# Rescheduling the attention RMS-norm side stages and moving their inverse root to Scalar and Vector

A Trainium2 kernel in raw Bass, reviewed for correctness before it was run.

## The reference

~~~python
import numpy as np
import jax
import jax.numpy as jnp
def _softmax(x, axis=-1):
    return jax.nn.softmax(x, axis=axis)
def _gelu(x):
    return jax.nn.gelu(x, approximate=True)
def _silu(x):
    return jax.nn.silu(x)
def _sigmoid(x):
    return jax.nn.sigmoid(x)
def _layernorm(x, axis=-1, eps=1e-05):
    m = jnp.mean(x, axis=axis, keepdims=True)
    v = jnp.var(x, axis=axis, keepdims=True)
    return (x - m) / jnp.sqrt(v + eps)
def _scatter_add(tgt, idx, src, axis=0):
    return tgt.at[idx].add(src)
def _segment_sum(src, seg, n):
    return jax.ops.segment_sum(src, seg, n)
kernel_name = 'mk_hybrid_d1_jaxref_r8_5dcdee'
def setup_inputs(seed: int=0):
    np.random.seed(seed)
    _w = jnp.asarray
    def _L0_attn_a_setup():
        import jax, jax.numpy as jnp
        import numpy as np
        DIM = 128
        H = 16
        HD = DIM // H // 2
        LAMBDA_INIT = 0.8 - 0.6 * float(np.exp(-0.3 * 0))
        EPS = 1e-05
        def _rms_norm(x, w, eps):
            return x * jax.lax.rsqrt(jnp.mean(jnp.square(x), axis=-1, keepdims=True) + eps) * w
        key = jax.random.key(seed)
        ks = jax.random.split(key, 9)
        B, N = (4, 512)
        return {'x': jax.random.normal(ks[0], (B, N, DIM), jnp.float32), 'w_qkv': jax.random.normal(ks[1], (3 * DIM, DIM), jnp.float32) * 0.02, 'w_proj': jax.random.normal(ks[2], (DIM, DIM), jnp.float32) * 0.02, 'b_proj': jnp.zeros((DIM,), jnp.float32), 'lambda_q1': jax.random.normal(ks[3], (HD,), jnp.float32) * 0.1, 'lambda_k1': jax.random.normal(ks[4], (HD,), jnp.float32) * 0.1, 'lambda_q2': jax.random.normal(ks[5], (HD,), jnp.float32) * 0.1, 'lambda_k2': jax.random.normal(ks[6], (HD,), jnp.float32) * 0.1, 'sub_norm_w': jnp.ones((2 * HD,), jnp.float32)}
    _L0_attn_a_in = _L0_attn_a_setup()
    def _L0_attn_b_setup():
        import jax, jax.numpy as jnp
        import numpy as np
        HID = 128
        HEADS = 16
        HEAD_DIM = HID // HEADS
        key = jax.random.key(seed)
        ks = jax.random.split(key, 6)
        N, S = (4, 512)
        scale = 1.0 / np.sqrt(HID)
        return {'x': jax.random.normal(ks[0], (N, S, HID), dtype=jnp.float32), 'Wq': jax.random.normal(ks[1], (HID, HID), dtype=jnp.float32) * scale, 'Wk': jax.random.normal(ks[2], (HID, HID), dtype=jnp.float32) * scale, 'Wv': jax.random.normal(ks[3], (HID, HID), dtype=jnp.float32) * scale, 'Wo': jax.random.normal(ks[4], (HID, HID), dtype=jnp.float32) * scale, 'bo': jnp.zeros((HID,), dtype=jnp.float32)}
    _L0_attn_b_in = _L0_attn_b_setup()
    def _L0_ffn_setup():
        import jax, jax.numpy as jnp
        import numpy as np
        TOP_K = 8
        key = jax.random.key(seed)
        ks = jax.random.split(key, 6)
        B, S, D, F, E = (2, 128, 128, 64, 64)
        x = jax.random.normal(ks[0], (B, S, D), dtype=jnp.float32)
        centroids = jax.random.normal(ks[1], (E, D), dtype=jnp.float32) * 0.05
        expert_biases = jnp.zeros((E,), dtype=jnp.float32)
        Ws_up = jax.random.normal(ks[2], (D, F), dtype=jnp.float32) / np.sqrt(D)
        Ws_down = jax.random.normal(ks[3], (F, D), dtype=jnp.float32) / np.sqrt(F)
        W_up = jax.random.normal(ks[4], (E, D, F), dtype=jnp.float32) / np.sqrt(D)
        W_down = jax.random.normal(ks[5], (E, F, D), dtype=jnp.float32) / np.sqrt(F)
        return {'x': x, 'centroids': centroids, 'expert_biases': expert_biases, 'Ws_up': Ws_up, 'Ws_down': Ws_down, 'W_up': W_up, 'W_down': W_down}
    _L0_ffn_in = _L0_ffn_setup()
    _d = {'L0_attn_a_x': _L0_attn_a_in['x'], 'L0_attn_a_w_qkv': _L0_attn_a_in['w_qkv'], 'L0_attn_a_w_proj': _L0_attn_a_in['w_proj'], 'L0_attn_a_b_proj': _L0_attn_a_in['b_proj'], 'L0_attn_a_lambda_q1': _L0_attn_a_in['lambda_q1'], 'L0_attn_a_lambda_k1': _L0_attn_a_in['lambda_k1'], 'L0_attn_a_lambda_q2': _L0_attn_a_in['lambda_q2'], 'L0_attn_a_lambda_k2': _L0_attn_a_in['lambda_k2'], 'L0_attn_a_sub_norm_w': _L0_attn_a_in['sub_norm_w'], 'L0_attn_b_Wq': _L0_attn_b_in['Wq'], 'L0_attn_b_Wk': _L0_attn_b_in['Wk'], 'L0_attn_b_Wv': _L0_attn_b_in['Wv'], 'L0_attn_b_Wo': _L0_attn_b_in['Wo'], 'L0_attn_b_bo': _L0_attn_b_in['bo'], 'L0_ffn_centroids': _L0_ffn_in['centroids'], 'L0_ffn_expert_biases': _L0_ffn_in['expert_biases'], 'L0_ffn_Ws_up': _L0_ffn_in['Ws_up'], 'L0_ffn_Ws_down': _L0_ffn_in['Ws_down'], 'L0_ffn_W_up': _L0_ffn_in['W_up'], 'L0_ffn_W_down': _L0_ffn_in['W_down']}
    _x0 = _d['L0_attn_a_x']
    _d['L0_attn_a_x'] = jax.random.normal(jax.random.fold_in(jax.random.key(seed), 1), (2, 1024, 128), dtype=_x0.dtype)
    del _x0
    return _d
def reference(L0_attn_a_x, L0_attn_a_w_qkv, L0_attn_a_w_proj, L0_attn_a_b_proj, L0_attn_a_lambda_q1, L0_attn_a_lambda_k1, L0_attn_a_lambda_q2, L0_attn_a_lambda_k2, L0_attn_a_sub_norm_w, L0_attn_b_Wq, L0_attn_b_Wk, L0_attn_b_Wv, L0_attn_b_Wo, L0_attn_b_bo, L0_ffn_centroids, L0_ffn_expert_biases, L0_ffn_Ws_up, L0_ffn_Ws_down, L0_ffn_W_up, L0_ffn_W_down):
    def _L0_attn_a_ref(x, w_qkv, w_proj, b_proj, lambda_q1, lambda_k1, lambda_q2, lambda_k2, sub_norm_w):
        import jax, jax.numpy as jnp
        import numpy as np
        DIM = 128
        H = 16
        HD = DIM // H // 2
        LAMBDA_INIT = 0.8 - 0.6 * float(np.exp(-0.3 * 0))
        EPS = 1e-05
        def _rms_norm(x, w, eps):
            return x * jax.lax.rsqrt(jnp.mean(jnp.square(x), axis=-1, keepdims=True) + eps) * w
        B, N, C = x.shape
        scale = HD ** (-0.5)
        qkv = x @ w_qkv.T
        q, k, v = jnp.split(qkv, 3, axis=-1)
        q = q.reshape(B, N, H, 2, HD)
        k = k.reshape(B, N, H, 2, HD)
        v = v.reshape(B, N, H, 2 * HD)
        lam = jnp.exp(jnp.sum(lambda_q1 * lambda_k1)) - jnp.exp(jnp.sum(lambda_q2 * lambda_k2)) + LAMBDA_INIT
        def sdpa(qi, ki):
            s = jnp.einsum('bnhd,bmhd->bhnm', qi, ki) * scale
            p = jax.nn.softmax(s, axis=-1)
            return jnp.einsum('bhnm,bmhe->bhne', p, v)
        a1 = sdpa(q[:, :, :, 0], k[:, :, :, 0])
        a2 = sdpa(q[:, :, :, 1], k[:, :, :, 1])
        o = a1 - lam * a2
        o = _rms_norm(o, sub_norm_w, EPS) * (1.0 - LAMBDA_INIT)
        o = o.transpose(0, 2, 1, 3).reshape(B, N, C)
        return o @ w_proj.T + b_proj
    def _L0_attn_b_ref(x, Wq, Wk, Wv, Wo, bo):
        import jax, jax.numpy as jnp
        import numpy as np
        HID = 128
        HEADS = 16
        HEAD_DIM = HID // HEADS
        N, S, _ = x.shape
        q = (x @ Wq).reshape(N, S, HEADS, HEAD_DIM)
        k = (x @ Wk).reshape(N, S, HEADS, HEAD_DIM)
        v = (x @ Wv).reshape(N, S, HEADS, HEAD_DIM)
        q = jnp.swapaxes(q, 1, 2)
        k = jnp.swapaxes(k, 1, 2)
        v = jnp.swapaxes(v, 1, 2)
        energy = jnp.einsum('nahd,nbhd->nab', q, k)
        attention = jax.nn.softmax(energy / np.sqrt(HEAD_DIM), axis=2)
        out = jnp.einsum('nab,nbsd->nasd', attention, v)
        out = out.reshape(N, S, HID)
        return out @ Wo + bo
    def _L0_ffn_ref(x, centroids, expert_biases, Ws_up, Ws_down, W_up, W_down):
        import jax, jax.numpy as jnp
        import numpy as np
        TOP_K = 8
        B, S, D = x.shape
        E = centroids.shape[0]
        T = B * S
        xf = x.reshape(T, D)
        shared = jax.nn.silu(xf @ Ws_up) @ Ws_down
        aff = xf @ centroids.T
        biased = aff + expert_biases
        _, idx = jax.lax.top_k(biased, TOP_K)
        sel = jnp.take_along_axis(aff, idx, axis=1)
        w = jax.nn.sigmoid(sel)
        w = w / (jnp.sum(w, axis=-1, keepdims=True) + 1e-08)
        cw = jnp.zeros((T, E), dtype=x.dtype).at[jnp.arange(T)[:, None], idx].add(w)
        h = jax.nn.silu(jnp.einsum('td,edf->etf', xf, W_up))
        y = jnp.einsum('etf,efd->etd', h, W_down)
        routed = jnp.einsum('etd,te->td', y, cw)
        return (shared + routed).reshape(B, S, D)
    x = L0_attn_a_x
    x = x + _L0_attn_a_ref(_layernorm(x, axis=-1), L0_attn_a_w_qkv, L0_attn_a_w_proj, L0_attn_a_b_proj, L0_attn_a_lambda_q1, L0_attn_a_lambda_k1, L0_attn_a_lambda_q2, L0_attn_a_lambda_k2, L0_attn_a_sub_norm_w)
    x = x + _L0_ffn_ref(_layernorm(x, axis=-1), L0_ffn_centroids, L0_ffn_expert_biases, L0_ffn_Ws_up, L0_ffn_Ws_down, L0_ffn_W_up, L0_ffn_W_down)
    x = x + _L0_attn_b_ref(_layernorm(x, axis=-1), L0_attn_b_Wq, L0_attn_b_Wk, L0_attn_b_Wv, L0_attn_b_Wo, L0_attn_b_bo)
    x = x + _L0_ffn_ref(_layernorm(x, axis=-1), L0_ffn_centroids, L0_ffn_expert_biases, L0_ffn_Ws_up, L0_ffn_Ws_down, L0_ffn_W_up, L0_ffn_W_down)
    return x
_drawn_inputs = setup_inputs
def setup_inputs(seed=0):
    import zlib
    import numpy as np
    out = dict(_drawn_inputs(seed))
    spreads = {'L0_attn_a_b_proj': (0.0, 0.1),
     'L0_attn_a_sub_norm_w': (1.0, 0.2),
     'L0_attn_b_bo': (0.0, 0.1),
     'L0_ffn_expert_biases': (0.0, 0.1)}
    factors = {'L0_attn_a_lambda_q1': 8.0,
     'L0_attn_a_lambda_k1': 8.0,
     'L0_attn_a_lambda_q2': 8.0,
     'L0_attn_a_lambda_k2': 8.0}
    for name, (base, spread) in spreads.items():
        noise = np.random.default_rng([zlib.crc32(name.encode()), seed]).standard_normal(out[name].shape)
        drawn = base * np.exp(spread * noise) if base else spread * noise
        out[name] = jnp.asarray(drawn.astype(out[name].dtype))
    for name, factor in factors.items():
        out[name] = (out[name] * factor).astype(out[name].dtype)
    return out
~~~

## The kernel before

This version passed the check below.

Parts that the change does not touch are left out, as marked.

~~~python
from contextlib import ExitStack
import numpy as np
import concourse.bass as bass
from concourse import mybir
F32 = mybir.dt.float32
F32R = mybir.dt.float32r
BF16 = mybir.dt.bfloat16
ALU = mybir.AluOpType
ACT = mybir.ActivationFunctionType
AX_X = mybir.AxisListType.X
P = 128
BATCH, SEQ, DIM = 2, 1024, 128
NT = BATCH * SEQ // P
TB = SEQ // P
TOK = BATCH * SEQ
BANK = 512
NCH = TOK // BANK
LN_EPS = 1e-5
HEADS_A = 16
HD_A = DIM // HEADS_A // 2
SUBS = 2 * HEADS_A
R = 4
GPB = SUBS // R
NG = BATCH * GPB
VD = 2 * HD_A
SCALE_A = HD_A ** -0.5
LAMBDA_INIT = 0.8 - 0.6 * float(np.exp(-0.3 * 0))
EPS_A = 1e-5
Q_SLOTS = (0, 0, 0, 1, 1, 2)
K_SLOTS = (0, 1, 2, 0, 1, 0)
SHIFT_ROW = HD_A * len(Q_SLOTS)
STRIP = 32
QPG = 2 * TB
NQ = NG * QPG
LEAD = 20
BODY = 2 * QPG
HEAD_Q = 4
LOOPS = (NQ - BODY) // BODY
PRING = 4
HEADS_B = 16
HD_B = DIM // HEADS_B
SCALE_B = float(1.0 / np.sqrt(HD_B))
S0 = HEADS_B
S1 = SEQ // S0
E, F, TOPK = 64, 64, 8
PAIRS = E // 2
UNITS = PAIRS + 1
LAG = 4
HPLACES = LAG + 1
def max_pass_items():
    index = {}
    for g in range(-LEAD, NQ + 4):
        for key in quad_items(g):
            index[key] = len(index)
    return index
def quad_items(g):
    items = []
    if 0 <= g + LEAD < NQ:
        items.append(("max", g + LEAD, 0))
    if (g + 3) % QPG == 0 and 0 <= (g + 3) // QPG < NG:
        items.append(("shift", (g + 3) // QPG))
    if g >= 10 and (g - 10) % TB == 0 and (g - 10) // TB < 2 * NG:
        items.append(("out", (g - 10) // TB // 2, (g - 10) // TB % 2))
    if 0 <= g + LEAD < NQ:
        items.append(("max", g + LEAD, 1))
    return items
ITEM = max_pass_items()
ITEMS_PER_BODY = 2 * BODY + 2 + 4
def ring_order(names):
    return {n: i for i, n in enumerate(names)}
A_ITEM = ring_order(["wT", "centT"] + [("xT", c) for c in range(NCH)] + [("va", c) for c in range(NCH)])
D_ITEM = ring_order([("qk", j, c) for c in range(NCH) for j in range(2)])
SIDE = {
    NQ - 19: [("rms_squares", 0)], NQ - 18: [("rms_scale", 0)],
    NQ - 14: [("heads_T", 0)], NQ - 13: [("proj", 0), ("stats", ("f", 0)), ("norm", ("f", 0))],
    NQ - 11: [("x_T", ("f", 0))], NQ - 9: [("affinity", 0), ("top", 0)], NQ - 8: [("sum", 0)], NQ - 5: [("gate_T", 0)],
    (0, 3): [("rms_squares", 1)], (0, 4): [("heads_T", 1), ("rms_scale", 1)],
    (0, 6): [("proj", 1)], (0, 7): [("stats", ("f", 1))],
    (0, 9): [("norm", ("f", 1))], (0, 12): [("x_T", ("f", 1))], (0, 15): [("affinity", 1)], (0, 17): [("top", 1)],
    (0, 20): [("sum", 1)], (0, 24): [("gate_T", 1)],
}
for n in (1, 2, 4):
    SIDE.update({
        (n, 1): [("heads_T", n + 1)] if n < NCH else [],
        (n, 3): [("proj", n + 1)] if n < NCH else [],
        (n, 4): [("stats", ("f", n + 1))],
        (n, 6): [("norm", ("f", n + 1))],
        (n, 8): [("y_T", n - 1)],
        (n, 9): [("stats", ("b", n - 1))],
        (n, 10): [("x_T", ("f", n + 1))],
        (n, 11): [("norm", ("b", n - 1))],
        (n, 13): [("affinity", n + 1)], (n, 15): [("x_T", ("b", n - 1)), ("top", n + 1)],
        (n, 18): [("sum", n + 1)], (n, 22): [("gate_T", n + 1)],
    })
for n, b in ((2, 0), (4, 1)):
    SIDE.update({
# ... lines 97 to 100 left out
        (n + 1, 7): [("y_T", n)],
        (n + 1, 10): [("out_b", 2 * b)], (n + 1, 11): [("stats", ("f", 2 * b + NCH))],
        (n + 1, 12): [("out_b", 2 * b + 1)],
        (n + 1, 13): [("norm", ("f", 2 * b + NCH))],
        (n + 1, 15): [("x_T", ("f", 2 * b + NCH))] + ([("stats", ("b", 2))] if b == 0 else []),
        (n + 1, 17): [("norm", ("b", 2))] if b == 0 else [],
        (n + 1, 18): [("affinity", 2 * b + NCH)],
        (n + 1, 20): [("top", 2 * b + NCH)] + ([("x_T", ("b", 2))] if b == 0 else []),
        (n + 1, 22): [("sum", 2 * b + NCH)], (n + 1, 26): [("gate_T", 2 * b + NCH)],
    })
SIDE.update({
    (6, 1): [("stats", ("f", 7))], (6, 3): [("norm", ("f", 7))],
    (6, 6): [("x_T", ("f", 7))], (6, 8): [("y_T", 5)],
    (6, 10): [("affinity", 7)], (6, 12): [("top", 7)], (6, 15): [("sum", 7)], (6, 20): [("gate_T", 7)],
    (7, 8): [("y_T", 6)],
    (8, 0): [("y_T", 7)],
})
SIDE_STEPS = sorted([k for k in SIDE if isinstance(k, int)]) + sorted([k for k in SIDE if not isinstance(k, int)])
SIDE_ITEM = ring_order([st for k in SIDE_STEPS for st in SIDE[k] if st[0] in (
    "heads_T", "proj", "x_T", "affinity", "gate_T", "y_T", "gram", "gram_k", "q_k", "energy", "mix_T", "v_mix",
    "v_all", "out_b")])
LN = ring_order([st[1] for k in SIDE_STEPS for st in SIDE[k] if st[0] == "stats"])
TAIL_BANK, SIDE_BANK = 1, 7
DOWN_BANK = 6
def chunk_of(key):
    return key[1] % NCH
def hybrid_layer(nc, x, w_qkv, w_proj, b_proj, lam_q1, lam_k1, lam_q2, lam_k2, sub_w,
                 w_q, w_k, w_v, w_o, b_o, cent, e_bias, ws_up, ws_down, w_up, w_down, out):
    ctx = ExitStack()
    with ctx:
        used = {}
        def sb(name, shape, dt=F32, where=ctx):
            used[where] = used.get(where, 0) + int(np.prod(shape[1:])) * (2 if dt == BF16 else 4)
            return where.enter_context(nc.sbuf_tensor(name, shape, dt))
        def sem(name):
            return ctx.enter_context(nc.semaphore(name))
        X = sb("X", [P, NT, DIM])
        XC = sb("XC", [P, NT, DIM])
        SQ = sb("SQ", [P, NT, DIM])
        XT = sb("XT", [P, TOK])
        ln_s = sb("ln_s", [P, NT]); ln_m = sb("ln_m", [P, NT]); ln_v = sb("ln_v", [P, NT])
        ln_r = sb("ln_r", [P, NT]); ln_t = sb("ln_t", [P, NT])
        WUH = sb("WUH", [P, E * F], F32R); WUL = sb("WUL", [P, E * F], F32R)
        WDH = sb("WDH", [P, PAIRS * DIM], F32R); WDL = sb("WDL", [P, PAIRS * DIM], F32R)
        WSUH = sb("WSUH", [P, P], F32R); WSUL = sb("WSUL", [P, P], F32R)
        WSDH = sb("WSDH", [P, DIM], F32R); WSDL = sb("WSDL", [P, DIM], F32R)
        SEL = sb("SEL", [P, PAIRS * P], F32R)
        ident = sb("ident", [P, P]); identb = sb("identb", [P, P], BF16)
        WQKV = sb("WQKV", [P, 3, DIM]); WPRJ = sb("WPRJ", [P, DIM]); CENT = sb("CENT", [E, DIM])
        WT = sb("WT", [P, 4, DIM])
        CT = sb("CT", [P, E]); WVT = sb("WVT", [P, DIM])
        T8 = sb("T8", [P, HD_B]); H16 = sb("H16", [P, HEADS_B])
        BLK = sb("BLK", [P, DIM])
        WB = sb("WB", [P, 4, DIM])
        BPROJ = sb("BPROJ", [P, DIM]); BO = sb("BO", [P, DIM]); EBIAS = sb("EBIAS", [P, E])
        SUBW = sb("SUBW", [P, 2, VD])
        LAM = sb("LAM", [P, 4, HD_A]); lam_p = sb("lam_p", [P, 2, HD_A]); lam_s = sb("lam_s", [P, 2])
        ln_st = sb("ln_st", [P, 2, 4, 6]); ln_mv = sb("ln_mv", [P, 2, 4, 2]); ln_ve = sb("ln_ve", [P, 2, 4])
        ln_inv = sb("ln_inv", [P, 2, 4]); ln_tmp = sb("ln_tmp", [P, 2, 4])
        rms_r = sb("rms_r", [P, TB * GPB * 2])
        POWER = sb("POWER", [P, 1])
        top8 = sb("top8", [P, 4, TOPK]); wsum = sb("wsum", [P, 4]); wrec = sb("wrec", [P, 4])
        lam_e = sb("lam_e", [P, 2]); neg_lam = sb("neg_lam", [P, 1])
        VALL = XC[:].rearrange("p t c -> p (t c)").rearrange("p (g t v) -> p g t v", g=NG, t=TB)
        O = XT[:].rearrange("p (g t v) -> p g t v", g=NG, t=TB)
        kept = used[ctx]
        prep = ExitStack()
        RAWU = sb("RAWU", [P, E * F], where=prep); RAWD = sb("RAWD", [P, PAIRS * DIM], where=prep)
        PARTS = sb("PARTS", [P, 3, 2, TOK], BF16, where=prep)
        R1 = XC[:, 0:2 * BANK // DIM, :].rearrange("p t c -> p (t c)").rearrange("p (j n) -> p j n", j=2)
        SELF = SQ
        RAWSU = sb("RAWSU", [P, P], where=prep); RAWSD = sb("RAWSD", [P, DIM], where=prep)
        ZEROS = sb("ZEROS", [P, SEQ], BF16, where=prep); ONES = sb("ONES", [P, SEQ], BF16, where=prep)
        prep.close()
        attn = ExitStack()
        PR = sb("PR", [P, PRING, R, BANK], where=attn)
        KB = sb("KB", [P, 2, R, SEQ], BF16, where=attn)
        QB = sb("QB", [P, 2, SEQ], BF16, where=attn)
        VG = sb("VG", [P, 2, TB, 2, STRIP], where=attn)
        OTS = sb("OTS", [P, 2, BANK], where=attn)
        SHP = sb("SHP", [P, 2, 3 * R * TB], BF16, where=attn)
        SHT = sb("SHT", [3 * R * TB, 2, P], BF16, where=attn)
        ZERO = sb("ZERO", [P, R * TB], where=attn)
        front = used[attn]
        QA = sb("QA", [P, 2, R, SEQ], BF16, where=attn)
        KA = sb("KA", [P, 2, SEQ], BF16, where=attn)
        NEGMAX = sb("NEGMAX", [P, 2, R * TB], where=attn); SHR = sb("SHR", [P, R * TB], where=attn)
        RD = sb("RD", [P, 4 * R], where=attn); TM = sb("TM", [P, 4 * R, VD], where=attn)
        attn.close()
        SI = sb("SI", [P, 3, BANK]); HF = sb("HF", [P, HPLACES, BANK])
        HH = sb("HH", [P, HPLACES, BANK], F32R); HL = sb("HL", [P, HPLACES, BANK], F32R)
        YS = sb("YS", [P, BANK])
        GRAM = sb("GRAM", [P, BATCH, DIM]); GK = sb("GK", [P, BATCH, DIM])
        QK = sb("QK", [P, DIM]); QKR = sb("QKR", [P, HEADS_B])
        EN = sb("EN", [P, HEADS_B]); en_m = sb("en_m", [P, 1]); en_s = sb("en_s", [P, 1]); en_r = sb("en_r", [P, 1])
        MIXT = sb("MIXT", [P, DIM]); MIX = sb("MIX", [P, DIM]); VMIX = sb("VMIX", [P, BATCH, DIM])
        VP = sb("VP", [P, BATCH, S0, S1]); RT = sb("RT", [P, BATCH, SEQ])
        sb("gap", [P, (front - (used[ctx] - kept)) // 4])
        XH = sb("XH", [P, TOK], F32R); XL = sb("XL", [P, TOK], F32R)
        CWT = sb("CWT", [P, 2, BANK], F32R)
        HSQ, CH = SQ[:, 0:TB, :], SQ[:, TB:TB + 4, :]
        AFF, BI, EX, BR = (SQ[:, j:j + 2, :].rearrange("p t c -> p (t c)").rearrange("p (t e) -> p t e", e=E)
                           for j in (TB + 4, TB + 6, 0, 2))
        rms_s, rms_t = (SQ[:, TB + 4 + j, :] for j in range(2))
        PS = ctx.enter_context(nc.psum_tensor("PS", [P, 8, BANK], F32))
        q_stack = nc.dram_tensor("q_stack", (NG, R, STRIP, SEQ), BF16, kind="Internal").ap()
        k_stack = nc.dram_tensor("k_stack", (NG, R, STRIP, SEQ), BF16, kind="Internal").ap()
        mixed_d = nc.dram_tensor("mixed_d", (BATCH, S0, HEADS_B, HD_B, S1), F32, kind="Internal").ap()
        shift_d = nc.dram_tensor("shift_d", (2, 3, R, SEQ), BF16, kind="Internal").ap()
        ld_x, ld_w, ld_mix, ld_exp, ld_b = (sem(n) for n in ("ld_x", "ld_w", "ld_mix", "ld_exp", "ld_b"))
        ident_ok, identb_ok, const_ok, sel_f, sel_r = (sem(n) for n in ("ident_ok", "identb_ok", "const_ok", "sel_f", "sel_r"))
        a_full, a_free, d_full, d_free = (sem(n) for n in ("a_full", "a_free", "d_full", "d_free"))
        dve_step = sem("dve_step")
        pool_step = sem("pool_step")
        xc_ok, sq_ok, ve_ok, xn_ok = (sem(n) for n in ("xc_ok", "sq_ok", "ve_ok", "xn_ok"))
        lnr_ok = sem("lnr_ok")
        lam_in, lam_exp = sem("lam_in"), sem("lam_exp")
        qk_hi, qk_r1, qk_mid, qk_lo = (sem(n) for n in ("qk_hi", "qk_r1", "qk_mid", "qk_lo"))
        st_w = [sem(f"st_w{b}") for b in range(BATCH)]
        w_hi, w_lo = sem("w_hi"), sem("w_lo")
        xb_ok = sem("xb_ok")
        qa_ld = [sem(f"qa_ld{u}") for u in range(2)]
        kb_ld = [sem(f"kb_ld{u}") for u in range(2)]
        m_full, m_free, s_full, p_ready = (sem(n) for n in ("m_full", "m_free", "s_full", "p_ready"))
        av_done, o_evac, o_done, v_cp = (sem(n) for n in ("av_done", "o_evac", "o_done", "v_cp"))
        rd_ok, zeroed = sem("rd_ok"), sem("zeroed")
        sh_split, sh_w, sh_r = sem("sh_split"), sem("sh_w"), sem("sh_r")
        rms_sq, rms_var, rms_r_ok, rms_step, heads_ok = (
            sem(n) for n in ("rms_sq", "rms_var", "rms_r_ok", "rms_step", "heads_ok"))
        side_full, side_free = sem("side_full"), sem("side_free")
        ln_var, ln_r_ok, ln_xn = sem("ln_var"), sem("ln_r_ok"), sem("ln_xn")
        bi_ok, top_ok, picked, wrec_ok, route_step = (sem(n) for n in ("bi_ok", "top_ok", "picked", "wrec_ok", "route_step"))
        x_biased = sem("x_biased")
        xh_ok, xl_ok = sem("xh_ok"), sem("xl_ok")
        ex_ok, ch_ok = sem("ex_ok"), sem("ch_ok")
        z_full, silu_ok, c_full, hf_ok = (sem(n) for n in ("z_full", "silu_ok", "c_full", "hf_ok"))
        hh_ok, hl_ok, down_ok = sem("hh_ok"), sem("hl_ok"), sem("down_ok")
        y_evac = sem("y_evac")
        blk_ok, en_in, en_exp, mix_in = (sem(n) for n in ("blk_ok", "en_in", "en_exp", "mix_in"))
        mix_w = [sem(f"mix_w{b}") for b in range(BATCH)]
        mix_r = [sem(f"mix_r{b}") for b in range(BATCH)]
# ... lines 242 to 244 left out
        def _(sp):
# ... lines 246 to 281 left out
            STW = 16 * 2 * (len(Q_SLOTS) + 2)
# ... lines 283 to 311 left out
            group_loads(0, 1)
            with sp.Fori(0, NG // 2 - 2) as i:
                for s in (2, 3):
                    group_loads(i, s)
            for s in (NG - 2, NG - 1):
                group_loads(0, s, False)
            for b in range(BATCH):
# ... lines 319 to 330 left out
        def _(pool):
# ... lines 332 to 341 left out
                           w_down.rearrange("(j e) f d -> (e f) j d", e=2)).then_inc(ld_exp, 16)
            link(nc.gpsimd.memset(RAWSU[:], 0.0))
            link(nc.gpsimd.memset(RAWSD[:], 0.0))
            pool.dma_start(RAWSU[:, 0:F], ws_up).then_inc(ld_exp, 16)
            pool.dma_start(RAWSD[0:F, :], ws_down).then_inc(ld_exp, 16)
            for j, w in enumerate((w_q, w_k, w_v, w_o)):
                pool.dma_start(WB[:, j, :], w).then_inc(ld_b, 16)
            pool.wait_ge(ident_ok, 1)
            nc.gpsimd.tensor_copy(identb[:], ident[:]).then_inc(identb_ok, 1)
            nc.gpsimd.memset(ZEROS[:], 0.0).then_inc(const_ok, 1)
            nc.gpsimd.memset(ONES[:], 1.0).then_inc(const_ok, 1)
            nc.gpsimd.memset(QA[:].bitcast(F32), 0.0).then_inc(zeroed, 1)
            def root_inverse(r, t, v, done):
                link(nc.gpsimd.tensor_tensor(r, v, POWER[:].to_broadcast(list(v.shape)), op=ALU.pow))
                link(nc.gpsimd.tensor_tensor(t, r, r, op=ALU.mult))
                link(nc.gpsimd.tensor_tensor(t, t, v, op=ALU.mult))
                link(nc.gpsimd.tensor_scalar(t, t, -0.5, 1.5, ALU.mult, ALU.add))
                nc.gpsimd.tensor_tensor(r, r, t, op=ALU.mult).then_inc(done, 1)
            link(nc.gpsimd.memset(POWER[:], -0.5))
            pool.wait_ge(ve_ok, 1)
            root_inverse(ln_r[:], ln_t[:], ln_v[:], lnr_ok)
            pool.wait_ge(ld_mix, 16 * 9)
            pool.wait_ge(xc_ok, 1)
            nc.gpsimd.tensor_tensor(X[:], X[:], BPROJ[:].unsqueeze(1).to_broadcast([P, NT, DIM]), op=ALU.add).then_inc(xb_ok, 1)
            pool.wait_ge(sq_ok, 1)
            pool.wait_ge(ve_ok, 1)
            for h in range(2):
                sel = SELF[:].rearrange("p t c -> p (t c)").rearrange("p (j e f) -> p j e f", e=2, f=F)
                if h:
                    pool.wait_ge(sel_r, 1)
                link(nc.gpsimd.memset(SELF[:], 0.0))
                for base in (0, -E):
# ... lines 374 to 386 left out
            def values(u, g):
                pool.wait_ge(a_free, A_ITEM["va", NCH - 1] + 1)
                nc.gpsimd.tensor_copy(
                    VG[:, u, :, :, 0:VD],
                    VALL[:, bass.ds(g, 1), :, :].rearrange("p o t (h d) -> p (o t) h d", d=VD)).then_inc(v_cp, 1)
            def shift_parts(i, s):
                pool.wait_ge(m_free, i * ITEMS_PER_BODY + (ITEM["max", QPG * s + QPG - 1, 1] + 1))
                u, w = s % 2, R * TB
# ... lines 395 to 398 left out
                nc.gpsimd.tensor_tensor(SHP[:, u, w:2 * w], SHR[:], ZERO[:], op=ALU.add).then_inc(sh_split, 1)
                pool.wait_ge(sh_split, i * 8 + (4 * s + 3))
                nc.gpsimd.tensor_tensor(SHP[:, u, 2 * w:3 * w], SHR[:], SHP[:, u, w:2 * w], op=ALU.subtract).then_inc(sh_split, 1)
                pool.wait_ge(sh_split, i * 8 + (4 * s + 4))
            values(0, 0)
            values(1, 1)
            shift_parts(0, 0)
            with pool.Fori(0, LOOPS) as i:
                for s in (1, 2):
                    shift_parts(i, s)
                    pool.wait_ge(av_done, i * BODY + QPG * s)
                    values((s + 1) % 2, i * 2 + (s + 1))
            shift_parts(0, NG - 1)
            for where in SIDE_STEPS:
                for stage, arg in SIDE[where]:
                    if stage == "rms_scale":
                        heads = O[:, arg * GPB:(arg + 1) * GPB, :, :]
                        flat = heads.rearrange("p g t (h v) -> p (g t h) v", v=VD)
                        pool.wait_ge(rms_var, arg + 1)
                        root_inverse(rms_r[:], rms_t, rms_s, rms_r_ok)
                        pool.wait_ge(v_cp, NG)
                        pool.wait_ge(rms_r_ok, arg + 1)
                        nc.gpsimd.tensor_tensor(flat, flat, rms_r[:].unsqueeze(2).to_broadcast([P, TB * GPB * 2, VD]),
                                                op=ALU.mult).then_inc(rms_step, 1)
                        pool.wait_ge(rms_step, arg + 1)
                        nc.gpsimd.tensor_tensor(
                            XC[:, arg * TB:(arg + 1) * TB, :].rearrange("p t (g v) -> p t g v", v=2 * VD),
                            heads.rearrange("p g t v -> p t g v"),
                            SUBW[:].rearrange("p j v -> p (j v)").unsqueeze(1).unsqueeze(1).to_broadcast([P, TB, GPB, 2 * VD]),
                            op=ALU.mult).then_inc(heads_ok, 1)
                    elif stage == "x_T" and arg[0] == "f":
                        cols = slice(chunk_of(arg) * BANK, (chunk_of(arg) + 1) * BANK)
                        pool.wait_ge(xh_ok, arg[1] + 1)
                        nc.gpsimd.tensor_tensor(XL[:, cols], XT[:, cols], XH[:, cols].bitcast(F32), op=ALU.subtract).then_inc(xl_ok, 1)
                    elif stage == "stats":
                        n = LN[arg]
                        pool.wait_ge(ln_var, n + 1)
                        root_inverse(ln_inv[:, n % 2, :], ln_tmp[:, n % 2, :], ln_ve[:, n % 2, :], ln_r_ok)
                    elif stage == "affinity":
                        pool.wait_ge(side_free, SIDE_ITEM["affinity", arg] + 1)
                        nc.gpsimd.tensor_tensor(BI, AFF, EBIAS[:].unsqueeze(1).to_broadcast([P, 4, E]), op=ALU.add).then_inc(bi_ok, 1)
                    elif stage == "top":
                        pool.wait_ge(top_ok, arg + 1)
                        pool.wait_ge(ex_ok, arg + 1)
                        nc.gpsimd.tensor_tensor(EX, EX, BR, op=ALU.mult).then_inc(picked, 1)
                    elif stage == "sum":
                        pool.wait_ge(wrec_ok, arg + 1)
                        nc.gpsimd.tensor_tensor(EX, EX, wrec[:].unsqueeze(2).to_broadcast([P, 4, E]), op=ALU.mult).then_inc(route_step, 1)
                        pool.wait_ge(route_step, 2 * arg + 1)
                        nc.gpsimd.tensor_copy(CH[:, :, 0:E].bitcast(F32R), EX).then_inc(route_step, 1)
                        pool.wait_ge(route_step, 2 * arg + 2)
                        nc.gpsimd.tensor_tensor(CH[:, :, E:2 * E], EX, CH[:, :, 0:E], op=ALU.subtract).then_inc(ch_ok, 1)
                    elif stage == "x_T":
                        tiles = X[:, 4 * arg[1]:4 * arg[1] + 4, :]
                        pool.wait_ge(ln_xn, LN[arg] + 1)
                        nc.gpsimd.tensor_tensor(tiles, tiles, BO[:].unsqueeze(1).to_broadcast([P, 4, DIM]), op=ALU.add).then_inc(x_biased, 1)
        @block.scalar
        def _(act):
# ... lines 457 to 467 left out
            act.wait_ge(xc_ok, 1)
            nc.scalar.activation(SQ[:], XC[:], ACT.Square).then_inc(sq_ok, 1)
            for c in range(NCH):
                evac(("xT", c), XT[:, c * BANK:(c + 1) * BANK], lambda n: PS[:, n, :])
# ... lines 472 to 508 left out
                act.wait_ge(m_full, i * ITEMS_PER_BODY + before)
                nc.scalar.activation(OTS[:, half, :], PS[:, 7, :], ACT.Copy).then_inc(o_evac, 1)
            def side_evac(item, dst, src, func=ACT.Copy):
                act.wait_ge(side_full, SIDE_ITEM[item] + 1)
                nc.scalar.activation(dst, src, func).then_inc(side_free, 1)
            def side(where):
                bank = TAIL_BANK if isinstance(where, int) else SIDE_BANK
                for item in SIDE.get(where, ()):
                    stage, arg = item
                    if stage == "rms_squares":
                        act.wait_ge(o_done, 2 * GPB * (arg + 1) + 1)
                        if arg:
                            act.wait_ge(rms_r_ok, arg)
                        nc.scalar.activation(HSQ.rearrange("p t c -> p (t c)"),
                                             O[:, arg * GPB:(arg + 1) * GPB, :, :].rearrange("p g t v -> p (g t v)"),
                                             ACT.Square).then_inc(rms_sq, 1)
                    elif stage == "heads_T":
                        side_evac(item, XT[:, arg * BANK:(arg + 1) * BANK], PS[:, bank, :])
                    elif stage == "x_T":
                        cols = slice(chunk_of(arg) * BANK, (chunk_of(arg) + 1) * BANK)
                        act.wait_ge(side_full, SIDE_ITEM[item] + 1)
                        if arg[0] == "b" or arg[1] >= NCH:
                            act.wait_ge(xl_ok, arg[1] % NCH + 1)
                        if arg[0] == "b":
                            nc.scalar.activation(XT[:, cols], PS[:, bank, :], ACT.Copy).then_inc(side_free, 1)
                        else:
                            nc.scalar.activation(XT[:, cols], PS[:, bank, :], ACT.Copy)
                            nc.scalar.activation(XH[:, cols], PS[:, bank, :], ACT.Copy).then_inc(xh_ok, 1)
                            act.wait_ge(xh_ok, arg[1] + 1)
                            act.sem_inc(side_free, 1)
                    elif stage == "affinity":
                        side_evac(item, AFF, PS[:, bank, 0:4 * E].rearrange("p (t e) -> p t e", e=E))
                        act.wait_ge(side_free, SIDE_ITEM[item] + 1)
                        nc.scalar.activation(EX, AFF, ACT.Sigmoid).then_inc(ex_ok, 1)
                    elif stage == "gate_T":
                        side_evac(item, CWT[:, arg % 2, :], PS[:, bank, :])
                    elif stage == "soft_exp":
# ... lines 546 to 553 left out
            with act.Fori(0, LOOPS) as i:
                for s in range(HEAD_Q, HEAD_Q + BODY):
                    exp_quad(i, s)
            for s in range(NQ - BODY + HEAD_Q, NQ):
                exp_quad(0, s)
                side(s)
            evac_out(0, NQ + 1)
            def high(g):
                n, j = divmod(g, UNITS)
# ... lines 563 to 591 left out
        def _(dve):
# ... lines 593 to 597 left out
            def layernorm():
                link(nc.vector.tensor_reduce(ln_s[:], X[:], axis=AX_X, op=ALU.add))
                link(nc.vector.tensor_scalar(ln_m[:], ln_s[:], 1.0 / DIM, None, ALU.mult))
                nc.vector.tensor_tensor(XC[:], X[:], ln_m[:].unsqueeze(2).to_broadcast([P, NT, DIM]), op=ALU.subtract).then_inc(xc_ok, 1)
                dve.wait_ge(sq_ok, 1)
                link(nc.vector.tensor_reduce(ln_s[:], SQ[:], axis=AX_X, op=ALU.add))
                nc.vector.tensor_scalar(ln_v[:], ln_s[:], 1.0 / DIM, LN_EPS, ALU.mult, ALU.add).then_inc(ve_ok, 1)
                dve.wait_ge(lnr_ok, 1)
                for c in range(NCH):
                    t = XC[:, 4 * c:4 * c + 4, :]
                    nc.vector.tensor_tensor(t, t, ln_r[:, 4 * c:4 * c + 4].unsqueeze(2).to_broadcast([P, 4, DIM]), op=ALU.mult).then_inc(xn_ok, 1)
            dve.wait_ge(ident_ok, 1)
            link(nc.vector.tensor_reduce(T8[:], ident[:].rearrange("p (a d) -> p d a", d=HD_B), axis=AX_X, op=ALU.add))
            link(nc.vector.tensor_reduce(H16[:], ident[:].rearrange("p (a d) -> p a d", d=HD_B), axis=AX_X, op=ALU.add))
            nc.vector.tensor_copy(BLK[:].rearrange("p (a d) -> p a d", d=HD_B),
                                  H16[:].unsqueeze(2).to_broadcast([P, HEADS_B, HD_B])).then_inc(blk_ok, 1)
            dve.wait_ge(ld_mix, 16 * 9)
            for j in range(2):
# ... lines 616 to 638 left out
            def max_quad(i, s):
                at = i * ITEMS_PER_BODY
                for key in quad_items(s):
# ... lines 642 to 655 left out
                    else:
# ... lines 657 to 660 left out
                        ob = i * 8 + 2 * n
                        nc.vector.reciprocal(RD[:], rows[:, :, VD]).then_inc(rd_ok, 1)
                        dve.wait_ge(rd_ok, ob + 1)
                        second = RD[:].rearrange("p (m s) -> p m s", s=2)[:, :, 1]
                        nc.vector.tensor_scalar(second, second, neg_lam[:], None, ALU.mult).then_inc(rd_ok, 1)
                        dve.wait_ge(rd_ok, ob + 2)
                        nc.vector.tensor_tensor(TM[:], rows[:, :, 0:VD], RD[:].unsqueeze(2).to_broadcast([P, 4 * R, VD]),
                                                op=ALU.mult).then_inc(m_free, 1)
                        dve.wait_ge(m_free, at + (it + 1))
# ... lines 670 to 683 left out
                nc.vector.tensor_tensor(HL[:, place, :], HF[:, place, :], HH[:, place, :].bitcast(F32), op=ALU.subtract).then_inc(hl_ok, 1)
            def side(where):
                bank = TAIL_BANK if isinstance(where, int) else SIDE_BANK
                for item in SIDE.get(where, ()):
                    stage, arg = item
                    if item in SIDE_ITEM and stage in ("proj", "out_b", "y_T", "gram", "gram_k", "q_k", "energy", "mix_T", "v_mix"):
                        dve.wait_ge(side_full, SIDE_ITEM[item] + 1)
                    if stage == "rms_scale":
                        dve.wait_ge(rms_sq, arg + 1)
                        link(nc.vector.tensor_reduce(rms_s, HSQ.rearrange("p t c -> p (t c)").rearrange("p (m v) -> p m v", v=VD),
                                                     axis=AX_X, op=ALU.add))
                        nc.vector.tensor_scalar(rms_s, rms_s, 1.0 / VD, EPS_A, ALU.mult, ALU.add).then_inc(rms_var, 1)
                    elif stage in ("proj", "out_b"):
                        tiles = X[:, 4 * arg:4 * arg + 4, :].rearrange("p t c -> p (t c)")
                        if stage == "proj":
                            dve.wait_ge(xb_ok, 1)
                        else:
                            dve.wait_ge(x_biased, arg + 1)
                        nc.vector.tensor_tensor(tiles, tiles, PS[:, bank, :], op=ALU.add).then_inc(side_free, 1)
                    elif stage == "y_T":
                        tiles = X[:, 4 * (arg % NCH):4 * (arg % NCH) + 4, :].rearrange("p t c -> p (t c)")
                        nc.vector.tensor_tensor(tiles, tiles, PS[:, bank, :], op=ALU.add).then_inc(side_free, 1)
                    elif stage == "stats":
                        n, c = LN[arg], chunk_of(arg)
                        before = {"f": ("proj", c) if arg[1] < NCH else ("out_b", c), "b": ("y_T", c)}[arg[0]]
                        dve.wait_ge(side_free, SIDE_ITEM[before] + 1)
                        for t in range(4):
# ... lines 711 to 715 left out
                        nc.vector.tensor_scalar(ln_ve[:, n % 2, :], ln_mv[:, n % 2, :, 1], LN_EPS, None, ALU.add).then_inc(ln_var, 1)
                    elif stage == "norm":
                        n, c = LN[arg], chunk_of(arg)
                        dve.wait_ge(ln_r_ok, n + 1)
# ... lines 720 to 722 left out
                        last.then_inc(ln_xn, 1)
                    elif stage == "top":
                        dve.wait_ge(bi_ok, arg + 1)
                        for t in range(4):
# ... lines 727 to 731 left out
                        nc.vector.tensor_tensor(BR, BR, BI, op=ALU.not_equal).then_inc(top_ok, 1)
                    elif stage == "sum":
                        dve.wait_ge(picked, arg + 1)
                        link(nc.vector.tensor_reduce(wsum[:], EX, axis=AX_X, op=ALU.add))
                        link(nc.vector.tensor_scalar(wsum[:], wsum[:], 1e-8, None, ALU.add))
                        nc.vector.reciprocal(wrec[:], wsum[:]).then_inc(wrec_ok, 1)
                    elif stage == "gram":
                        nc.vector.tensor_copy(GRAM[:, arg, :], PS[:, bank, 0:DIM]).then_inc(side_free, 1)
                    elif stage == "gram_k":
                        nc.vector.tensor_copy(GK[:, arg, :], PS[:, bank, 0:DIM]).then_inc(side_free, 1)
                    elif stage == "q_k":
                        by_head = "p (h d) -> p h d"
                        link(nc.vector.tensor_tensor(QK[:].rearrange(by_head, d=HD_B), PS[:, bank, 0:DIM].rearrange(by_head, d=HD_B),
                                                     T8[:].unsqueeze(1).to_broadcast([P, HEADS_B, HD_B]), op=ALU.mult))
                        nc.vector.tensor_reduce(QKR[:], QK[:].rearrange(by_head, d=HD_B), axis=AX_X, op=ALU.add).then_inc(side_free, 1)
                    elif stage == "energy":
# ... lines 748 to 751 left out
                    elif stage == "soft_mix":
                        dve.wait_ge(en_exp, arg + 1)
                        link(nc.vector.tensor_reduce(en_s[:], EN[:], axis=AX_X, op=ALU.add))
                        link(nc.vector.reciprocal(en_r[:], en_s[:]))
                        link(nc.vector.tensor_scalar(EN[:], EN[:], en_r[:], None, ALU.mult))
                        nc.vector.tensor_tensor(MIXT[:].rearrange("p (h d) -> p h d", d=HD_B),
                                                EN[:].unsqueeze(2).to_broadcast([P, HEADS_B, HD_B]),
                                                T8[:].unsqueeze(1).to_broadcast([P, HEADS_B, HD_B]), op=ALU.mult).then_inc(mix_in, 1)
                    elif stage == "mix_T":
                        nc.vector.tensor_copy(MIX[:], PS[:, bank, 0:DIM]).then_inc(side_free, 1)
                    elif stage == "v_mix":
                        nc.vector.tensor_copy(VMIX[:, arg, :], PS[:, bank, 0:DIM]).then_inc(side_free, 1)
            for s in range(NQ - BODY + HEAD_Q, NQ + 4):
                max_quad(0, s)
                side(s)
            dve.wait_ge(o_done, 2 * NG + 1)
            for n in range(2 * NCH):
                for j in range(UNITS):
# ... lines 770 to 784 left out
        def _(pe):
# ... lines 786 to 791 left out
            def transposes(tiles):
                def put(n):
                    for j, t in enumerate(tiles):
                        last = nc.tensor.transpose(PS[:, n, j * P:j * P + t.shape[0]], t, ident[0:t.shape[0], 0:t.shape[0]])
                    return last
                return put
# ... lines 798 to 874 left out
            def quad(i, s, with_scores=True):
# ... lines 876 to 884 left out
                m_items(i, items[cut:])
            def side(where):
                bank = TAIL_BANK if isinstance(where, int) else SIDE_BANK
                for item in SIDE.get(where, ()):
                    stage, arg = item
                    if item not in SIDE_ITEM:
# ... lines 891 to 893 left out
                    else:
                        pe.wait_ge(m_free, ITEM["max", NQ - 1, 1] + 1)
                    if stage == "heads_T":
                        pe.wait_ge(heads_ok, arg // 2 + 1)
                        last = transposes([XC[:, 4 * arg + j, :] for j in range(4)])(bank)
                    elif stage == "proj":
                        last = tokens(XT, WT[:, 3, :], arg)(bank)
                    elif stage == "x_T":
                        c = chunk_of(arg)
                        pe.wait_ge(ln_xn, LN[arg] + 1)
# ... lines 904 to 975 left out
            pe.wait_ge(m_free, len(ITEM))
            pe.wait_ge(o_evac, 2 * NG)
            for n in range(2 * NCH):
                pe.wait_ge(xl_ok, n + 1)
                pe.wait_ge(side_free, SIDE_ITEM["gate_T", n] + 1)
                for j in range(UNITS):
                    up(n, j)
# ... lines 983 to 989 left out
_INS = ["L0_attn_a_x", "L0_attn_a_w_qkv", "L0_attn_a_w_proj", "L0_attn_a_b_proj", "L0_attn_a_lambda_q1",
# ... lines 991 to 993 left out
_OUTS = [((BATCH, SEQ, DIM), "float32")]
def kernel(**inputs):
# ... lines 996 to 1001 left out
    for name in _INS:
        a = _np.ascontiguousarray(inputs[name])
        arrays[f"in_{name}_dram"] = a
        args.append(nc.dram_tensor(f"in_{name}_dram", a.shape, _mybir.dt.from_np(a.dtype), kind="ExternalInput").ap())
    for i, (shape, dtype) in enumerate(_OUTS):
        dt = _mybir.dt.from_np(_np.dtype(dtype))
        args.append(nc.dram_tensor(f"out_{i}_dram", shape, dt, kind="ExternalOutput").ap())
# ... lines 1009 to 1012 left out
~~~

## The change

The change takes the slow power operation of the attention RMS norm off GpSimd. ScalarE now computes a square root, VectorE takes its reciprocal, and GpSimd keeps only one Newton step and the two scaling multiplies. Batch 0's norm moves up to step NQ-28, so that its head transposes and projection can start as soon as the max pass is over. Batch 1's norm moves from the start of the first FFN chunk to units 21 and 22, before its heads are needed at (1, 1).

~~~diff
--- before.py
+++ after.py
@@ -70,15 +70,14 @@
     return {n: i for i, n in enumerate(names)}
 A_ITEM = ring_order(["wT", "centT"] + [("xT", c) for c in range(NCH)] + [("va", c) for c in range(NCH)])
 D_ITEM = ring_order([("qk", j, c) for c in range(NCH) for j in range(2)])
 SIDE = {
-    NQ - 19: [("rms_squares", 0)], NQ - 18: [("rms_scale", 0)],
-    NQ - 14: [("heads_T", 0)], NQ - 13: [("proj", 0), ("stats", ("f", 0)), ("norm", ("f", 0))],
-    NQ - 11: [("x_T", ("f", 0))], NQ - 9: [("affinity", 0), ("top", 0)], NQ - 8: [("sum", 0)], NQ - 5: [("gate_T", 0)],
-    (0, 3): [("rms_squares", 1)], (0, 4): [("heads_T", 1), ("rms_scale", 1)],
-    (0, 6): [("proj", 1)], (0, 7): [("stats", ("f", 1))],
+    NQ - 28: [("rms_squares", 0), ("rms_scale", 0)],
+    NQ - 19: [("heads_T", 0)], NQ - 17: [("proj", 0), ("stats", ("f", 0))], NQ - 16: [("norm", ("f", 0))],
+    NQ - 13: [("x_T", ("f", 0))], NQ - 10: [("affinity", 0)], NQ - 9: [("top", 0)], NQ - 8: [("sum", 0)], NQ - 4: [("gate_T", 0)],
+    (0, 4): [("heads_T", 1)], (0, 6): [("proj", 1)], (0, 7): [("stats", ("f", 1))],
     (0, 9): [("norm", ("f", 1))], (0, 12): [("x_T", ("f", 1))], (0, 15): [("affinity", 1)], (0, 17): [("top", 1)],
-    (0, 20): [("sum", 1)], (0, 24): [("gate_T", 1)],
+    (0, 20): [("sum", 1)], (0, 21): [("rms_squares", 1)], (0, 22): [("rms_scale", 1)], (0, 25): [("gate_T", 1)],
 }
 for n in (1, 2, 4):
     SIDE.update({
         (n, 1): [("heads_T", n + 1)] if n < NCH else [],
@@ -200,9 +199,9 @@
         CWT = sb("CWT", [P, 2, BANK], F32R)
         HSQ, CH = SQ[:, 0:TB, :], SQ[:, TB:TB + 4, :]
         AFF, BI, EX, BR = (SQ[:, j:j + 2, :].rearrange("p t c -> p (t c)").rearrange("p (t e) -> p t e", e=E)
                            for j in (TB + 4, TB + 6, 0, 2))
-        rms_s, rms_t = (SQ[:, TB + 4 + j, :] for j in range(2))
+        rms_s, rms_sd, rms_t = (SQ[:, TB + 4 + j, :] for j in range(3))
         PS = ctx.enter_context(nc.psum_tensor("PS", [P, 8, BANK], F32))
         q_stack = nc.dram_tensor("q_stack", (NG, R, STRIP, SEQ), BF16, kind="Internal").ap()
         k_stack = nc.dram_tensor("k_stack", (NG, R, STRIP, SEQ), BF16, kind="Internal").ap()
         mixed_d = nc.dram_tensor("mixed_d", (BATCH, S0, HEADS_B, HD_B, S1), F32, kind="Internal").ap()
@@ -224,10 +223,10 @@
         m_full, m_free, s_full, p_ready = (sem(n) for n in ("m_full", "m_free", "s_full", "p_ready"))
         av_done, o_evac, o_done, v_cp = (sem(n) for n in ("av_done", "o_evac", "o_done", "v_cp"))
         rd_ok, zeroed = sem("rd_ok"), sem("zeroed")
         sh_split, sh_w, sh_r = sem("sh_split"), sem("sh_w"), sem("sh_r")
-        rms_sq, rms_var, rms_r_ok, rms_step, heads_ok = (
-            sem(n) for n in ("rms_sq", "rms_var", "rms_r_ok", "rms_step", "heads_ok"))
+        rms_sq, rms_var, rms_sd_ok, rms_r_ok, rms_step, heads_ok = (
+            sem(n) for n in ("rms_sq", "rms_var", "rms_sd_ok", "rms_r_ok", "rms_step", "heads_ok"))
         side_full, side_free = sem("side_full"), sem("side_free")
         ln_var, ln_r_ok, ln_xn = sem("ln_var"), sem("ln_r_ok"), sem("ln_xn")
         bi_ok, top_ok, picked, wrec_ok, route_step = (sem(n) for n in ("bi_ok", "top_ok", "picked", "wrec_ok", "route_step"))
         x_biased = sem("x_biased")
@@ -350,15 +349,17 @@
             nc.gpsimd.tensor_copy(identb[:], ident[:]).then_inc(identb_ok, 1)
             nc.gpsimd.memset(ZEROS[:], 0.0).then_inc(const_ok, 1)
             nc.gpsimd.memset(ONES[:], 1.0).then_inc(const_ok, 1)
             nc.gpsimd.memset(QA[:].bitcast(F32), 0.0).then_inc(zeroed, 1)
-            def root_inverse(r, t, v, done):
-                link(nc.gpsimd.tensor_tensor(r, v, POWER[:].to_broadcast(list(v.shape)), op=ALU.pow))
+            def newton(r, t, v, done):
                 link(nc.gpsimd.tensor_tensor(t, r, r, op=ALU.mult))
                 link(nc.gpsimd.tensor_tensor(t, t, v, op=ALU.mult))
                 link(nc.gpsimd.tensor_scalar(t, t, -0.5, 1.5, ALU.mult, ALU.add))
                 nc.gpsimd.tensor_tensor(r, r, t, op=ALU.mult).then_inc(done, 1)
             link(nc.gpsimd.memset(POWER[:], -0.5))
+            def root_inverse(r, t, v, done):
+                link(nc.gpsimd.tensor_tensor(r, v, POWER[:].to_broadcast(list(v.shape)), op=ALU.pow))
+                newton(r, t, v, done)
             pool.wait_ge(ve_ok, 1)
             root_inverse(ln_r[:], ln_t[:], ln_v[:], lnr_ok)
             pool.wait_ge(ld_mix, 16 * 9)
             pool.wait_ge(xc_ok, 1)
@@ -407,21 +408,22 @@
                 for s in (1, 2):
                     shift_parts(i, s)
                     pool.wait_ge(av_done, i * BODY + QPG * s)
                     values((s + 1) % 2, i * 2 + (s + 1))
-            shift_parts(0, NG - 1)
             for where in SIDE_STEPS:
+                if where == NQ - 19:
+                    shift_parts(0, NG - 1)
                 for stage, arg in SIDE[where]:
                     if stage == "rms_scale":
                         heads = O[:, arg * GPB:(arg + 1) * GPB, :, :]
                         flat = heads.rearrange("p g t (h v) -> p (g t h) v", v=VD)
-                        pool.wait_ge(rms_var, arg + 1)
-                        root_inverse(rms_r[:], rms_t, rms_s, rms_r_ok)
+                        pool.wait_ge(rms_r_ok, arg + 1)
+                        newton(rms_r[:], rms_t, rms_s, rms_step)
                         pool.wait_ge(v_cp, NG)
-                        pool.wait_ge(rms_r_ok, arg + 1)
+                        pool.wait_ge(rms_step, 2 * arg + 1)
                         nc.gpsimd.tensor_tensor(flat, flat, rms_r[:].unsqueeze(2).to_broadcast([P, TB * GPB * 2, VD]),
                                                 op=ALU.mult).then_inc(rms_step, 1)
-                        pool.wait_ge(rms_step, arg + 1)
+                        pool.wait_ge(rms_step, 2 * arg + 2)
                         nc.gpsimd.tensor_tensor(
                             XC[:, arg * TB:(arg + 1) * TB, :].rearrange("p t (g v) -> p t g v", v=2 * VD),
                             heads.rearrange("p g t v -> p t g v"),
                             SUBW[:].rearrange("p j v -> p (j v)").unsqueeze(1).unsqueeze(1).to_broadcast([P, TB, GPB, 2 * VD]),
@@ -517,12 +519,15 @@
                     stage, arg = item
                     if stage == "rms_squares":
                         act.wait_ge(o_done, 2 * GPB * (arg + 1) + 1)
                         if arg:
-                            act.wait_ge(rms_r_ok, arg)
+                            act.wait_ge(rms_var, arg)
                         nc.scalar.activation(HSQ.rearrange("p t c -> p (t c)"),
                                              O[:, arg * GPB:(arg + 1) * GPB, :, :].rearrange("p g t v -> p (g t v)"),
                                              ACT.Square).then_inc(rms_sq, 1)
+                    elif stage == "rms_scale":
+                        act.wait_ge(rms_var, arg + 1)
+                        nc.scalar.activation(rms_sd, rms_s, ACT.Sqrt).then_inc(rms_sd_ok, 1)
                     elif stage == "heads_T":
                         side_evac(item, XT[:, arg * BANK:(arg + 1) * BANK], PS[:, bank, :])
                     elif stage == "x_T":
                         cols = slice(chunk_of(arg) * BANK, (chunk_of(arg) + 1) * BANK)
@@ -692,8 +697,10 @@
                         dve.wait_ge(rms_sq, arg + 1)
                         link(nc.vector.tensor_reduce(rms_s, HSQ.rearrange("p t c -> p (t c)").rearrange("p (m v) -> p m v", v=VD),
                                                      axis=AX_X, op=ALU.add))
                         nc.vector.tensor_scalar(rms_s, rms_s, 1.0 / VD, EPS_A, ALU.mult, ALU.add).then_inc(rms_var, 1)
+                        dve.wait_ge(rms_sd_ok, arg + 1)
+                        nc.vector.reciprocal(rms_r[:], rms_sd).then_inc(rms_r_ok, 1)
                     elif stage in ("proj", "out_b"):
                         tiles = X[:, 4 * arg:4 * arg + 4, :].rearrange("p t c -> p (t c)")
                         if stage == "proj":
                             dve.wait_ge(xb_ok, 1)
~~~

## The check

The check is the build for the chip, then a run in the instruction-level simulator with its race detector on. The run must end, and the outputs must be finite and agree with the reference within bounds. The ways it can end:

A. it passes
B. a data race: two accesses to the same memory (SBUF, PSUM or DRAM) that nothing orders, a PSUM bank conflict among them
C. a semaphore race: a wait that different increments can meet, or an increment or clear that is not ordered with a wait and can change what the wait sees
D. deadlock or hang: instructions wait on each other for ever, whether the build finds the cycle, the simulator stops, or the run times out
E. NaN or inf turns up in an output or on the way
F. wrong values: finite, but they differ from the reference by more than the check allows
G. a read of memory that was never written or still holds another tile's data, or an access out of bounds
H. the build refuses the kernel: no space, an operand or instruction that the hardware rules do not allow, or a check of the builder such as low-precision accumulation
I. the chip stops the program with an error

## The review, before the run

**Batch 0 at step 228 (NQ-28).** ACT's and DVE's unrolled tails both start at `NQ - BODY + HEAD_Q` = 228, so the step is visited. `o_done` must reach 17. Batch 0's last "out" item runs at g = 130, so that count is long met.

The handshake is ACT Square, DVE reduce (`rms_var`), ACT Sqrt (`rms_sd_ok`), DVE reciprocal (`rms_r_ok`), Pool. Each engine waits on an earlier link. Before its side work DVE needs only PE's items of step 228. No cycle is visible.

**Pool order.** `values` runs 2 + 7·2 = 16 times, so `v_cp` ≥ NG is met before the scale writes XC over VALL. `shift_parts(0, NG - 1)` now sits at 237, a key of SIDE. It waits for max 255 (g = 235) and feeds the shift item at g = 237.

**Counts.** `rms_step` rises twice per batch and the waits are 2·arg+1 and 2·arg+2. `rms_r_ok`, `rms_var` and `rms_sd_ok` rise once per batch. All match.

**heads_T at 237.** The PE wait for `ITEM["max", NQ - 1, 1]` covers the max use of bank 1. Whether the shift item in the same step touches bank 1 is not shown; this is a small residual doubt.

**XH over QA.** The first `x_T` is at 243, after the last max item, so the reuse is ordered.

**Scratch in SQ.** The views are:
- HSQ is SQ tiles 0–7.
- EX is tiles 0–1, and BR is tiles 2–3.
- CH is tiles 8–11.
- AFF is tiles 12–13, and BI is tiles 14–15.
- `rms_s`, `rms_sd` and `rms_t` are tiles 12, 13 and 14.

`rms_s`, `rms_sd` and `rms_t` for batch 1 fall on AFF and BI of chunk 1. Those are dead by then: DVE waited on `picked`, and Pool waited on `top_ok` and `ex_ok`. CH is disjoint from HSQ, so `gate_T` at (0, 25) keeps its input.

**HSQ against EX for batch 1: the least trustworthy place.** `("sum", 1)` is at (0, 20), `("rms_squares", 1)` at (0, 21) and `("gate_T", 1)` at (0, 25). In "sum", DVE reduces EX. Pool then rewrites EX with `wrec`, copies it into CH, and reads it again for the low part, signalling `ch_ok`.

At (0, 21) ACT writes all of HSQ, including EX. Its only waits are `o_done` ≥ 33, already met, and `rms_var` ≥ 1, met at step 228. Neither says anything about chunk 1's `ch_ok`.

PE's consumption of CH comes with `gate_T`, four units later, so ACT cannot inherit that order. Pool's own wait on `rms_r_ok` follows ACT's write rather than preceding it. `z_full` for unit 21 is signalled before PE reaches (0, 25).

The old place, (0, 3), was safe. ACT had already evacuated `gate_T` of chunk 0, and that transpose needs CH finished. The new wait covers only the earlier reader of HSQ itself, not the tenant that shares its bytes.

The timing is also close. Pool's three passes over 256 elements start only after DVE's reduce and reciprocal. The GPSIMD page of the Trainium skill gives about 2.6 cycles per element for two inputs, so the chain takes roughly 1.5–2 µs. ACT is about one unit away and tends to run ahead of DVE. If the write lands first, chunk 1's gates become squared head outputs. The detector should object first.

**Hang at (0, 22).** ACT waits on DVE's side work of the same unit. The order of `high` against `side` is not shown, but (0, 21) comes earlier.

**Numerics and build.** Sqrt, reciprocal and one Newton step are accurate enough. One extra semaphore is harmless, and the operand shapes are all [P, 128].

Chances: A 7%, B 80%, C 1%, D 4%, E 1%, F 5%, G 1%, H 1%, I 0%.

Forecast: B

## The result

The version failed with a data race.

~~~text
RaceCondition: Single-core race (core 0)
WRITE(SQ) without proper synchronization with prior op READ(SQ) which is Pool instruction #143, but this WRITE is only synchronized with Pool instructions through #142.
Prior Instruction I-600 :  PL TensorTensor wait:S[ex_ok]>=2 out=[dt.float32@SQ_set:[[2048, 128], [1, 256]]] in=[dt.float32@SQ_set:[[2048, 128], [1, 256]], dt.float32@SQ_set+256:[[2048, 128], [1, 256]]] op=AluOpType.mult  update:S[picked]++1
Current Instruction I-2034 : ACT Activation wait:S[rms_var]>=1 out=[dt.float32@SQ_set:[[2048, 128], [1, 1024]]] in=[dt.float32@XT_set+1024:[[2048, 128], [1, 1024]], 0, 1, 0] func=ActivationFunctionType.Square  update:S[rms_sq]++1
~~~

## The repair

A later version passed the same check. Against the failing version:

~~~diff
--- before.py
+++ after.py
@@ -70,19 +70,19 @@
     return {n: i for i, n in enumerate(names)}
 A_ITEM = ring_order(["wT", "centT"] + [("xT", c) for c in range(NCH)] + [("va", c) for c in range(NCH)])
 D_ITEM = ring_order([("qk", j, c) for c in range(NCH) for j in range(2)])
 SIDE = {
     NQ - 28: [("rms_squares", 0), ("rms_scale", 0)],
     NQ - 19: [("heads_T", 0)], NQ - 17: [("proj", 0), ("stats", ("f", 0))], NQ - 16: [("norm", ("f", 0))],
     NQ - 13: [("x_T", ("f", 0))], NQ - 10: [("affinity", 0)], NQ - 9: [("top", 0)], NQ - 8: [("sum", 0)], NQ - 4: [("gate_T", 0)],
     (0, 4): [("heads_T", 1)], (0, 6): [("proj", 1)], (0, 7): [("stats", ("f", 1))],
     (0, 9): [("norm", ("f", 1))], (0, 12): [("x_T", ("f", 1))], (0, 15): [("affinity", 1)], (0, 17): [("top", 1)],
-    (0, 20): [("sum", 1)], (0, 21): [("rms_squares", 1)], (0, 22): [("rms_scale", 1)], (0, 25): [("gate_T", 1)],
+    (0, 20): [("sum", 1)], (0, 24): [("rms_squares", 1)], (0, 25): [("rms_scale", 1), ("gate_T", 1)],
 }
 for n in (1, 2, 4):
     SIDE.update({
         (n, 1): [("heads_T", n + 1)] if n < NCH else [],
         (n, 3): [("proj", n + 1)] if n < NCH else [],
         (n, 4): [("stats", ("f", n + 1))],
         (n, 6): [("norm", ("f", n + 1))],
         (n, 8): [("y_T", n - 1)],
         (n, 9): [("stats", ("b", n - 1))],
@@ -514,19 +514,19 @@
                 act.wait_ge(side_full, SIDE_ITEM[item] + 1)
                 nc.scalar.activation(dst, src, func).then_inc(side_free, 1)
             def side(where):
                 bank = TAIL_BANK if isinstance(where, int) else SIDE_BANK
                 for item in SIDE.get(where, ()):
                     stage, arg = item
                     if stage == "rms_squares":
                         act.wait_ge(o_done, 2 * GPB * (arg + 1) + 1)
                         if arg:
-                            act.wait_ge(rms_var, arg)
+                            act.wait_ge(ch_ok, NCH // 2)
                         nc.scalar.activation(HSQ.rearrange("p t c -> p (t c)"),
                                              O[:, arg * GPB:(arg + 1) * GPB, :, :].rearrange("p g t v -> p (g t v)"),
                                              ACT.Square).then_inc(rms_sq, 1)
                     elif stage == "rms_scale":
                         act.wait_ge(rms_var, arg + 1)
                         nc.scalar.activation(rms_sd, rms_s, ACT.Sqrt).then_inc(rms_sd_ok, 1)
                     elif stage == "heads_T":
                         side_evac(item, XT[:, arg * BANK:(arg + 1) * BANK], PS[:, bank, :])
                     elif stage == "x_T":
~~~

## Which parts matter

Each of these was run through the same check:

- only the part of the repair at lines 79 to 79 (from `(0, 20): [("sum", 1)], (0, 21): [("rms_squares", 1)], (0, 22): [("rms_`) of the failing version: failed with a data race, as before
- only the part of the repair at lines 523 to 523 (from `act.wait_ge(rms_var, arg)`) of the failing version: passed the check

## Why

**The shared bytes.** `HSQ, CH = SQ[:, 0:TB, :], SQ[:, TB:TB + 4, :]` puts HSQ on tiles 0–7 of SQ. The next definition puts `EX` on tiles 0–1 and `BR` on tiles 2–3. One ACT Square into HSQ therefore overwrites EX and BR, part of the routing scratch of the FFN.

**The change.** Batch 1's square moved from (0, 3) to (0, 21), and its wait changed from `act.wait_ge(rms_r_ok, arg)` to `act.wait_ge(rms_var, arg)`.

At (0, 3) the latest tenant of EX was chunk 0. ACT had already evacuated `gate_T` of chunk 0 at NQ-5. That transpose needs the CH made from EX, so ACT's own program order supplied the ordering.

At (0, 21) the tenant is chunk 1. Its EX is filled by ACT's Sigmoid at (0, 15), multiplied by Pool for `("top", 1)` at (0, 17) and normalised for `("sum", 1)` at (0, 20). Its `gate_T` comes only at (0, 25), so that ordering is no longer available.

**The waits left on ACT:**
- `o_done` ≥ 2·8·2 + 1 = 33 is met when the attention output is complete.
- `rms_var` ≥ 1 is met by DVE at step NQ-28, for batch 0.

Both were met long before chunk 1 was routed, so neither holds ACT back.

**The message.** I-600 waits `ex_ok>=2`, multiplies SQ by SQ+256 over 256 elements and increments `picked`. That is `nc.gpsimd.tensor_tensor(EX, EX, BR, op=ALU.mult).then_inc(picked, 1)` with arg = 1. I-2034 is the Square. It reads XT from 1024, which is batch 1's half of O, and writes 1024 elements of SQ from its start.

ACT is ordered with Pool only through #142, and the multiply is #143. In Pool's order the `affinity` add comes just before that multiply. DVE waits for that add through `bi_ok` before `top`, so ACT probably inherited #142 through DVE's later work. The lines that would prove this are left out. In the lines shown, DVE waits for this `picked` increment only in `sum` at (0, 20), and by the message ACT had inherited nothing from DVE after that wait.

Pool's three `sum` instructions come after #143, so they were unordered with the Square too. The message names one pair.

**The repair.** `act.wait_ge(ch_ok, NCH // 2)` waits for 2, because NCH = 4. `ch_ok` rises once per `sum`, so 2 means that chunk 1's final subtract, the last reader of EX, has completed.

The wait also covers DVE. Pool's `sum` waits on `wrec_ok`, which DVE raises after reducing EX. That point also follows DVE's batch 0 reduction of HSQ, so the dropped `rms_var` wait loses nothing. This is a real ordering and not a silenced check. Run alone, this line passed.

Moving the square to (0, 24) and the scale to (0, 25), run alone, still failed with a data race. Distance in the schedule by itself orders nothing. The move may spare ACT a stall at the new wait, but no timing is shown. The wait alone passed with `rms_scale` still at (0, 22), so that placement does not hang.

**Not settled.** The outputs of the failing run are not shown, nor is the pair reported when only the schedule moved.

## On a chip

It can go wrong there. The Trainium skill's architecture overview says that engines run in parallel and meet only through semaphores, and by the tool's report nothing orders ACT's Square with Pool's work on EX. If the Square lands early, chunk 1's gates are built from squared head outputs; if Pool writes EX after it, part of batch 1's squares is spoiled. Either would most likely give finite but wrong results, while a Square that happens to land late would do no harm; no chip run is shown.

## The review in hindsight

The forecast was right, and so was the place. The deciding step was to list every tenant of tiles 0–7 and then test ACT's two waits against the newest one: "Neither says anything about chunk 1's `ch_ok`." It also explained why (0, 3) had been safe, and it named the semaphore that the repair waits on.

One part was narrower than the fault. The review put the collision in the `sum` stage, with "Pool's three passes over 256 elements". The tool reported one instruction earlier, the `picked` multiply of `("top", 1)`. ACT's waits did not cover that multiply either: DVE waits on `picked` only at (0, 20), one unit before the Square. Asking for the first Pool access to EX that ACT had not inherited, and not only the last, might have reached it, though the lines that fix what ACT had inherited are left out.

The two leftover doubts, the hang at (0, 22) and bank 1 at step 237, are closed by the run with only the wait changed. It kept both placements and passed.

## What to carry to other kernels

When a stage moves to another place in a schedule, list again every view that shares its bytes and find which one holds them at the new place. An ordering that covered the tenant at the old place need not cover the tenant at the new one. Check, for each engine that touches the current tenant, that a wait orders its last access before the overwrite; here the wait on `ch_ok` covered Pool and, through `wrec_ok`, DVE. Moving the overwrite a few steps later still raced here, while the one wait passed.
